# A change to a kernel

A Trainium2 kernel in raw Bass. Each change is traced through the code before it is run; then its result is given, and at the end why.

## The inputs

From the reference program:

~~~python
kernel_name = 'mk_adj_preln_d1_adj_r2_7d6f76'
_drawn_inputs = setup_inputs
def setup_inputs(seed: int=0):
    np.random.seed(seed)
    _w = jnp.asarray
    def _rec_inputs():
        import jax
        import jax.numpy as jnp
        _gk = jax.random.key(seed)
        x = -0.0005963 + 1.001 * jax.random.normal(jax.random.fold_in(_gk, 1), (64, 128, 384), jnp.float32)
        _a = jax.random.bernoulli(jax.random.fold_in(_gk, 2), 0.03125, (64, 128, 128))
        adj = _a
        return (x, adj)
    x, adj = _rec_inputs()
    def _L0_gnn_setup():
        import jax, jax.numpy as jnp
        import numpy as np
        ATT_HEAD = 12
        IN_DIM = 384
        OUT_DIM = IN_DIM // ATT_HEAD
        LEAKY_ALPHA = 0.2
        B, N = (8, 256)
        key = jax.random.key(seed)
        ks = jax.random.split(key, 8)
        feat_in = jax.random.normal(ks[0], (B, N, IN_DIM), dtype=jnp.float32)
        adj = jax.random.randint(ks[1], (B, N, N), 0, 2) > 0
        lim_W = float(np.sqrt(6.0 / (IN_DIM + OUT_DIM)))
        W = jax.random.uniform(ks[2], (ATT_HEAD, IN_DIM, OUT_DIM), minval=-lim_W, maxval=lim_W, dtype=jnp.float32)
        b = jnp.zeros((OUT_DIM,), dtype=jnp.float32)
        lim_w = float(np.sqrt(6.0 / (OUT_DIM + 1)))
        w_src = jax.random.uniform(ks[3], (ATT_HEAD, OUT_DIM, 1), minval=-lim_w, maxval=lim_w, dtype=jnp.float32)
        w_dst = jax.random.uniform(ks[4], (ATT_HEAD, OUT_DIM, 1), minval=-lim_w, maxval=lim_w, dtype=jnp.float32)
        std_H = float(np.sqrt(2.0 / (IN_DIM + IN_DIM)))
        H_w = jax.random.normal(ks[5], (IN_DIM, IN_DIM), dtype=jnp.float32) * std_H
        H_b = jax.random.normal(ks[6], (IN_DIM,), dtype=jnp.float32) * 0.01
        return {'feat_in': feat_in, 'adj': adj, 'W': W, 'b': b, 'w_src': w_src, 'w_dst': w_dst, 'H_w': H_w, 'H_b': H_b}
    _L0_gnn_all = _L0_gnn_setup()
    _L0_gnn_in = {k: v for k, v in _L0_gnn_all.items() if k in ('W', 'b', 'w_src', 'w_dst', 'H_w', 'H_b')}
    del _L0_gnn_all
    return {'x': x, 'adj': adj, 'L0_gnn_W': _L0_gnn_in['W'], 'L0_gnn_b': _L0_gnn_in['b'], 'L0_gnn_w_src': _L0_gnn_in['w_src'], 'L0_gnn_w_dst': _L0_gnn_in['w_dst'], 'L0_gnn_H_w': _L0_gnn_in['H_w'], 'L0_gnn_H_b': _L0_gnn_in['H_b']}
def setup_inputs(seed=0):
    import zlib
    import numpy as np
    out = dict(_drawn_inputs(seed))
    spreads = {'L0_gnn_b': (0.0, 0.1)}
    factors = {'L0_gnn_w_src': 3.24, 'L0_gnn_H_b': 34.149}
    for name, (base, spread) in spreads.items():
        noise = np.random.default_rng([zlib.crc32(name.encode()), seed]).standard_normal(out[name].shape)
        drawn = base * np.exp(spread * noise) if base else spread * noise
        out[name] = jnp.asarray(drawn.astype(out[name].dtype))
    for name, factor in factors.items():
        out[name] = (out[name] * factor).astype(out[name].dtype)
    return out
~~~

## The kernel

This version passes the check below. Parts that the changes do not touch are left out, as marked.

~~~python
from contextlib import ExitStack
import concourse.bass as bass
from concourse import mybir
F32 = mybir.dt.float32
BF16 = mybir.dt.bfloat16
F16 = mybir.dt.float16
ALU = mybir.AluOpType
ACT = mybir.ActivationFunctionType
AX = mybir.AxisListType
P = 128
NB = 64
D = 384
H = 12
E = D // H
KC = D // P
DG = 4
# ... lines 17 to 23 stand in the diff
UNITS = H // UG
SLOTS = 9
NK = 4 * H
EXW = NK + 1
W_, Q_, R_, U_ = (slice(i * H, (i + 1) * H) for i in range(4))
WS = 64.0
CAP = 1e13
DEG = -200.0
def build(nc, x, adjT, W, b, w_src, w_dst, HwT, H_b, out):
    with ExitStack() as ctx:
        def sb(name, shape, dt=F32):
            return ctx.enter_context(nc.sbuf_tensor(name, shape, dt))
        def bank(name):
            return ctx.enter_context(nc.psum_tensor(name, [P, 512], F32))
        def sem(name):
            return ctx.enter_context(nc.semaphore(name))
        W_sb = sb("W_sb", [P, 2, KC, D])
        W_hi = sb("W_hi", [P, 2, KC, D], F16)
        W_lo = sb("W_lo", [P, 2, KC, D], F16)
        ident = sb("ident", [P, P])
        ident_bf = sb("ident_bf", [P, P], BF16)
        ones_bf = sb("ones_bf", [P, P], BF16)
        deg_bf = sb("deg_bf", [P, 1], BF16)
        head_rows = sb("head_rows", [P, UG])
        minus_half = sb("minus_half", [P, 1])
        minus_one = sb("minus_one", [P, 1])
        dst_cols = sb("dst_cols", [P, KC * H])
        src_cols = sb("src_cols", [P, KC * H])
        proj = sb("proj", [P, KC, NK])
        BW = NK + 2 * D
        bias_row = sb("bias_row", [1, BW])
        bias_rest = sb("bias_rest", [1, BW])
        bias_part = sb("bias_part", [1, 3, BW], BF16)
        bias_tab = sb("bias_tab", [P, BW], BF16)
        warm = sb("warm", [P, 1])
        dst_row = sb("dst_row", [1, D])
        b_row = sb("b_row", [1, E])
        D_row = sb("D_row", [1, H])
        x_in = sb("x_in", [P, RING, D])
        adj_in = sb("adj_in", [P, RING, P], adjT.dtype)
        adj_bf = sb("adj_bf", [P, RING, P], BF16)
        adj_m = sb("adj_m", [P, RING, P])
        bn6 = sb("bn6", [P, 2, 6])
        mv = sb("mv", [P, RING, 2])
        veps = sb("veps", [P, RING, 1])
        rstd = sb("rstd", [P, RING, 1])
        nbias = sb("nbias", [P, RING, 1])
        h = sb("h", [P, RING, D])
        xh = sb("xh", [P, RING, D])
        hT_hi = sb("hT_hi", [P, 2, D], F16)
        hT_lo = sb("hT_lo", [P, 2, D], F16)
        th = sb("th", [P, 2, D])
        thT = sb("thT", [P, 2, D])
        gate = sb("gate", [P, RING, D])
        ex = sb("ex", [P, RING, EXW])
        uhv = sb("uhv", [P, RING, H * (E + 1)])
        Ew = sb("Ew", [P, UNITS, UG * P])
        rden = sb("rden", [P, H])
        f1 = sb("f1", [P, 2, D])
        ef = sb("ef", [P, 2, D])
        o_sb = sb("o_sb", [P, RING, D])
        rest = sb("rest", [P, 3, GB * H])
        parts = sb("parts", [P, 3, 3, GB * H], BF16)
        ind12 = sb("ind12", [P, GB * H], BF16)
        vtab = sb("vtab", [P, GB * P], BF16)
        rtab = sb("rtab", [P, GB * P], BF16)
        vT = sb("vT", [P, 2, UG, GB * P], BF16)
        rT = sb("rT", [P, 2, GB * P], BF16)
        ps_T = bank("ps_T")
        ps_hv = [bank("ps_hv0"), bank("ps_hv1")]
        ps_g = bank("ps_g")
        ps_m = bank("ps_m")
        ps_X = [bank("ps_X0"), bank("ps_X1")]
        ps_o = bank("ps_o")
        deg_ps = ps_m[:, P:P + GB * P]
        tab_ps = deg_ps.bitcast(BF16)
        pool_passed = sem("pool_passed")
        dve_passed = sem("dve_passed")
        sp_passed = sem("sp_passed")
        x_here = [sem("x_here0"), sem("x_here1")]
# ... lines 104 to 114 left out
        bn_done = sem("bn_done")
        stats_done = sem("stats_done")
        pool_step = sem("pool_step")
        norm_ready = sem("norm_ready")
        h_ready = sem("h_ready")
        xh_ready = sem("xh_ready")
        hT_made = sem("hT_made")
        hi_ready = sem("hi_ready")
        lo_ready = sem("lo_ready")
        w_hi_ready = sem("w_hi_ready")
        w_lo_ready = sem("w_lo_ready")
        hv_made = sem("hv_made")
        th_ready = sem("th_ready")
        gate_made = sem("gate_made")
        gate_ready = sem("gate_ready")
        thT_made = sem("thT_made")
        thT_ready = sem("thT_ready")
        sd_made = sem("sd_made")
        ex_ready = sem("ex_ready")
        hvb_made = sem("hvb_made")
        uhv_ready = sem("uhv_ready")
        ucol_ready = sem("ucol_ready")
        adj_cast = sem("adj_cast")
        deg_made = sem("deg_made")
        adj_ready = sem("adj_ready")
        r_capped = sem("r_capped")
        r_ready = sem("r_ready")
        tab_step = sem("tab_step")
        tab_ready = sem("tab_ready")
        tabT_made = sem("tabT_made")
        tabT_ready = sem("tabT_ready")
        X_made = sem("X_made")
        E_ready = sem("E_ready")
        o_made = sem("o_made")
        den_ready = sem("den_ready")
        f_ready = sem("f_ready")
        ef_ready = sem("ef_ready")
        mix_step = sem("mix_step")
# ... lines 153 to 158 stand in the diff
            eng.sem_inc(passed, 1)
# ... lines 160 to 174 stand in the diff
        NQ = NB // DG
        block = ctx.enter_context(nc.Block())
        @block.sync
        def _(sp):
            def load(q, par, n):
                need(sp, xh_ready, n - RING)
                if not isinstance(q, int):
                    settle(sp, sp_passed)
                need(sp, adj_cast, (q - 1) * (DG // GB))
                if not isinstance(q, int):
                    settle(sp, sp_passed)
                g = slice(par * DG, par * DG + DG)
                sp.dma_start(x_in[:, g, :], x_v[q]).then_inc(x_here[par], 16)
                sp.dma_start(adj_in[:, g, :], a_v[q]).then_inc(adj_here[par], 16)
            def store(q, par, n):
                sp.wait_ge(o_ready, n)
                settle(sp, sp_passed)
                g = slice(par * DG, par * DG + DG)
                sp.dma_start(o_v[q], o_sb[:, g, :]).then_inc(stored[par], 16)
            load(0, 0, DG)
            for t in range(KC):
                sp.dma_start(W_sb[:, 0, t, :], W[t * P:(t + 1) * P, :]).then_inc(weights_here, 16)
                sp.dma_start(W_sb[:, 1, t, :], HwT[t * P:(t + 1) * P, :]).then_inc(weights_here, 16)
            load(1, 1, 2 * DG)
            sp.wait_ge(bias_parts, 1)
            for p in range(3):
                sp.dma_start(bias_tab[p:p + 1, :], bias_part[:, p, :]).then_inc(biases_here, 16)
            load(2, 0, 3 * DG)
            load(3, 1, 4 * DG)
            with sp.Fori(0, NQ // 2 - 2) as it:
                for par in range(2):
                    store(it * 2 + par, par, (it * 2 + par + 1) * DG)
                    load(it * 2 + par + 4, par, (it * 2 + par + 5) * DG)
            for q in range(NQ - 4, NQ):
                store(q, q % 2, (q + 1) * DG)
            for par in range(2):
                sp.wait_ge(stored[par], 16 * (NQ // 2))
        @block.gpsimd
        def _(pool):
            pool.memset(minus_half[:, :], -0.5).then_inc(const_step, 1)
            pool.memset(ident[:, :], 0.0).then_inc(const_step, 1)
            pool.wait_ge(const_step, 2)
            pool.affine_select(out=ident[:, :], in_=ident[:, :], compare_op=ALU.not_equal, fill=1.0, base=0,
                               pattern=[[-1, P]], channel_multiplier=1).then_inc(idents, 1)
            pool.wait_ge(idents, 1)
# ... lines 220 to 227 stand in the diff
                    need(pool, o_made, (n - RING) * UNITS)
                    settle(pool, pool_passed)
                    pool.tensor_scalar(uhv[:, rl, E:H * (E + 1):E + 1], ex[:, rl, U_], WS, 0.0, ALU.mult,
# ... lines 231 to 247 stand in the diff
                    g = slice(par * GB, par * GB + GB)
                    pool.wait_ge(adj_here[(k + 1) // DG % 2], (it + (k + 1) // RING + 1) * 16)
                    need(pool, adj_ready, q + 1 - GR)
# ... lines 251 to 260 stand in the diff
                def kinds(t):
                    return t.rearrange("p k (b a) -> p k b a", b=GB)
                steps = [q * 4]
                def step(ins):
                    ins.then_inc(tab_step, 1)
                    steps[0] = steps[0] + 1
                    pool.wait_ge(tab_step, steps[0])
                    settle(pool, pool_passed)
                pool.wait_ge(r_ready, q + 1)
                need(pool, tabT_made, q)
                settle(pool, pool_passed)
                for kd in range(3):
                    last = pool.tensor_copy(kinds(parts[:, 0])[:, kd], exg[:, kd])
                step(last)
                for kd in range(3):
                    last = pool.tensor_tensor(kinds(rest)[:, kd], exg[:, kd], kinds(parts[:, 0])[:, kd],
                                              ALU.subtract)
                step(last)
                step(pool.tensor_copy(parts[:, 1], rest[:, :, :]))
                pool.tensor_copy(ind12[:, :].rearrange("p (b a) -> p b a", b=GB),
                                 ex[:, g, NK:NK + 1].broadcast_to((P, GB, H)))
                step(pool.tensor_tensor(parts[:, 2], rest[:, :, :], parts[:, 1], ALU.subtract))
                def table(t):
                    return t[:, :].rearrange("p (c s) -> p c s", s=32)[:, :, 0:UG * SLOTS]\
                        .rearrange("p c (m s) -> p c m s", m=UG)
                def one(p, kd, count):
                    return parts[:, p, kd, :].rearrange("p (c m o) -> p c m o", m=UG, o=1)\
                        .broadcast_to((P, GB * UNITS, UG, count))
                def many(kd, count):
                    return parts[:, 0:count, kd, :].rearrange("p s (c m) -> p c m s", m=UG)
                V, R = table(vtab), table(rtab)
                W, Q, Rr = range(3)
                pool.tensor_copy(V[:, :, :, 0:3], one(0, W, 3))
                pool.tensor_copy(V[:, :, :, 3:5], one(1, W, 2))
                pool.tensor_copy(V[:, :, :, 5:6], one(2, W, 1))
                pool.tensor_copy(V[:, :, :, 6:9], many(Q, 3))
                pool.tensor_copy(R[:, :, :, 0:3], many(Rr, 3))
                pool.tensor_copy(R[:, :, :, 3:5], many(Rr, 2))
                pool.tensor_copy(R[:, :, :, 5:6], one(0, Rr, 1))
                pool.tensor_copy(R[:, :, :, 6:9], ind12[:, :].rearrange("p (c m o) -> p c m o", m=UG, o=1)
                                 .broadcast_to((P, GB * UNITS, UG, 3))).then_inc(tab_ready, 1)
            every_slot(pool, slot)
        @block.scalar
# ... lines 304 to 351 stand in the diff
            act.wait_ge(zeroed, 2)
            for m in range(4):
                for cols, w in ((dst_cols, w_dst), (src_cols, w_src)):
                    act.dma_start(cols[E * m:E * m + E, m:m + 33:16],
                                  w.rearrange("(c m) e o -> m e (c o)", m=4)[m],
                                  allow_slow_non_contiguous=True).then_inc(proj_here, 16)
            act.wait_ge(const_step, 2)
            act.activation(warm[:, :], minus_half[:, :], ACT.Exp)
            def halve():
                act.wait_ge(weights_here, 32 * KC)
                for w in range(2):
                    for c in range(KC):
                        act.mul(W_hi[:, w, c, :], W_sb[:, w, c, :], WS).then_inc(w_hi_ready, 1)
                act.wait_ge(consts, 3)
            every_slot(act, slot, {0: halve})
        @block.vector
        def _(dve):
            dve.memset(dst_cols[:, :], 0.0).then_inc(zeroed, 1)
            dve.memset(src_cols[:, :], 0.0).then_inc(zeroed, 1)
            dve.memset(bias_tab[:, :], 0.0)
            dve.memset(ones_bf[:, :], 1.0)
            dve.memset(minus_one[:, :], -1.0)
            dve.memset(vtab[:, :], 0.0)
            dve.memset(rtab[:, :], 0.0)
            dve.memset(deg_bf[:, :], DEG).then_inc(consts, 1)
            def setup():
                dve.wait_ge(idents, 2)
                iv = ident[:, :].rearrange("p (g s) -> p g s", s=32)
                for m in range(UG):
                    last = dve.tensor_reduce(head_rows[:, m:m + 1], iv[:, :, SLOTS * m:SLOTS * m + SLOTS],
                                             AX.XY, ALU.add)
                last.then_inc(consts, 1)
                dve.wait_ge(rows_here, 48)
                dve.tensor_scalar(bias_row[:, NK:NK + D], bias_row[:, NK:NK + D], WS, None, ALU.mult)
                dve.tensor_reduce(D_row[:, :], dst_row[:, :].rearrange("p (a e) -> p a e", e=E), AX.X, ALU.add,
                                  apply_absolute_value=True).then_inc(bias_parts_step, 1)
                dve.tensor_scalar(bias_row[:, NK + D:BW].rearrange("p (a e) -> p a e", e=E),
                                  b_row[:, :].rearrange("p (o e) -> p o e", o=1).broadcast_to((1, H, E)),
                                  1.0, WS, ALU.add, ALU.mult)
                dve.wait_ge(bias_parts_step, 1)
                for cols, scale in ((W_, 1.0 - LEAKY), (Q_, 1.0), (R_, LEAKY - 1.0), (U_, -1.0)):
                    last = dve.tensor_scalar(bias_row[:, cols], D_row[:, :], scale, None, ALU.mult)
                last.then_inc(bias_parts_step, 1)
                dve.wait_ge(bias_parts_step, 2)
                dve.tensor_copy(bias_part[:, 0, :], bias_row[:, :]).then_inc(bias_parts_step, 1)
                dve.wait_ge(bias_parts_step, 3)
                dve.tensor_tensor(bias_rest[:, :], bias_row[:, :], bias_part[:, 0, :], ALU.subtract)\
                    .then_inc(bias_parts_step, 1)
                dve.wait_ge(bias_parts_step, 4)
                dve.tensor_copy(bias_part[:, 1, :], bias_rest[:, :]).then_inc(bias_parts_step, 1)
                dve.wait_ge(bias_parts_step, 5)
                dve.tensor_tensor(bias_part[:, 2, :], bias_rest[:, :], bias_part[:, 1, :], ALU.subtract)\
                    .then_inc(bias_parts, 1)
                dve.wait_ge(proj_here, 128)
                dv = dst_cols[:, :].rearrange("p (c a) -> p c a", a=H)
                sv = src_cols[:, :].rearrange("p (c a) -> p c a", a=H)
                for cols, w, scale in ((W_, dv, LEAKY - 1.0), (Q_, dv, -1.0), (R_, sv, LEAKY - 1.0), (U_, dv, 1.0)):
                    last = dve.tensor_scalar(proj[:, :, cols], w, scale, None, ALU.mult)
                last.then_inc(consts, 1)
            def setup_weights():
                for w in range(2):
                    for c in range(KC):
                        dve.wait_ge(w_hi_ready, KC * w + c + 1)
                        dve.scalar_tensor_tensor(out=W_lo[:, w, c, :], in0=W_sb[:, w, c, :], scalar=WS,
# ... lines 416 to 423 stand in the diff
                    out=Ew[:, u, :].rearrange("p (a i) -> p a i", a=UG),
                    in0=ps_X[u % 2][:, 0:UG * P].rearrange("p (a i) -> p a i", a=UG), scalar=1.0,
                    in1=adj_m[:, rm:rm + 1, :].broadcast_to((P, UG, P)), op0=ALU.max, op1=ALU.mult)\
# ... lines 427 to 466 stand in the diff
                    dve.wait_ge(ex_ready, n)
                    need(dve, o_made, (n - RING) * UNITS)
                    dve.tensor_tensor(
                        uhv[:, rl, :].rearrange("p (a e) -> p a e", a=H)[:, :, 0:E],
                        ps_hv[(k - 1) % 2][:, 0:D].rearrange("p (a e) -> p a e", a=H),
                        ex[:, rl, U_].rearrange("p (a o) -> p a o", o=1).broadcast_to((P, H, E)),
                        ALU.mult).then_inc(uhv_ready, 1)
                if live(c):
# ... lines 475 to 522 stand in the diff
                    last = pe.matmul(ps_X[u % 2][:, a * P:(a + 1) * P], vT[32 * u:32 * u + 32, par, a, cols],
# ... lines 524 to 541 stand in the diff
                hv, g = ps_hv[p0][:, 0:D], ps_g[:, 0:D]
                if live(n):
                    pe.wait_ge(hi_ready, n + 1)
                    need(pe, uhv_ready, n - 1)
# ... lines 546 to 632 stand in the diff
                pe.wait_ge(w_lo_ready, 2 * KC)
            pe.wait_ge(idents, 2)
            every_slot(pe, slot, {0: weights})
def kernel(x, adj, L0_gnn_W, L0_gnn_b, L0_gnn_w_src, L0_gnn_w_dst, L0_gnn_H_w, L0_gnn_H_b):
    import numpy as np
    import concourse.bacc as bacc
    from concourse.bass_utils import run_bass_kernel_spmd
    arrays = {
        "x": np.ascontiguousarray(x),
        "adjT": np.ascontiguousarray(np.transpose(adj, (0, 2, 1))),
        "W": np.ascontiguousarray(np.transpose(L0_gnn_W, (1, 0, 2))).reshape(D, D),
        "b": np.ascontiguousarray(L0_gnn_b),
        "w_src": np.ascontiguousarray(L0_gnn_w_src),
        "w_dst": np.ascontiguousarray(L0_gnn_w_dst),
        "HwT": np.ascontiguousarray(np.transpose(L0_gnn_H_w)),
        "H_b": np.ascontiguousarray(L0_gnn_H_b),
    }
    nc = bacc.Bacc("TRN2", target_bir_lowering=False, num_devices=1)
    args = [nc.dram_tensor(name, a.shape, mybir.dt.from_np(a.dtype), kind="ExternalInput").ap()
# ... lines 652 to 656 left out
~~~

## The check

Each version is built for the chip and then run in the instruction-level simulator with its race detector on. The run must end, and the outputs must be finite and agree with the reference within bounds. A version can fail by a data race, a semaphore race, a deadlock, NaN or inf, wrong values, a read of memory that it has not written, or a refusal by the build. The simulator fills memory that was never written with NaN and refuses most reads of bytes that still belong to an earlier tile.

## Change 1, to the kernel above

~~~diff
--- before.py
+++ after.py
@@ -17,7 +17,9 @@
 GB = 2
 RING = 8
 GR = RING // GB
-LAG = 3
+LAG = 4
+AHEAD = 3
+FIRST = LAG + 1
 EPS = 1e-5
 LEAKY = 0.2
 UG = 3
@@ -153,6 +155,8 @@
         o_ready = sem("o_ready")
         stored = [sem("stored0"), sem("stored1")]
         def need(eng, s, value):
+            if not isinstance(value, int):
+                assert value.min_val > 0
             if not isinstance(value, int) or value > 0:
                 eng.wait_ge(s, value)
         def settle(eng, passed):
@@ -160,15 +164,16 @@
         def live(n):
             return not isinstance(n, int) or 0 <= n < NB
         def every_slot(eng, slot, ahead={}):
-            for k in range(-2, RING):
+            turns = (NB - AHEAD - FIRST) // RING
+            for k in range(-AHEAD, RING + FIRST):
                 if k in ahead:
                     ahead[k]()
                 slot(0, k)
-            with eng.Fori(1, NB // RING - 1) as it:
-                for k in range(RING):
+            with eng.Fori(1, turns) as it:
+                for k in range(FIRST, RING + FIRST):
                     slot(it, k)
-            for k in range(RING + LAG + 1):
-                slot(NB // RING - 1, k)
+            for k in range(FIRST, NB + LAG + 1 - turns * RING):
+                slot(turns, k)
         x_v = x.rearrange("(q b) p d -> q p b d", b=DG)
         a_v = adjT.rearrange("(q b) j i -> q j b i", b=DG)
         o_v = out.rearrange("(q b) p d -> q p b d", b=DG)
@@ -220,8 +225,8 @@
             pool.tensor_copy(ident_bf[:, :], ident[:, :]).then_inc(idents, 1)
             def slot(it, k):
                 n = it * RING + k
-                n1, n2 = n + 1, n + 2
-                r1, r2 = (k + 1) % RING, (k + 2) % RING
+                n1, n2, n3 = n + 1, n + 2, n + 3
+                r2, r3 = (k + 2) % RING, (k + 3) % RING
                 if live(n - 1):
                     rl = (k - 1) % RING
                     pool.wait_ge(ex_ready, n)
@@ -231,17 +236,17 @@
                                        ALU.add).then_inc(ucol_ready, 1)
                 if k % GB == 0 and live(n - GB):
                     tables(it * GR + k // GB - 1, (k // GB - 1) % GR)
-                if live(n2):
-                    pool.wait_ge(stats_done, n2 + 1)
-                    need(pool, h_ready, n2 + 1 - RING)
+                if live(n3):
+                    pool.wait_ge(stats_done, n3 + 1)
+                    need(pool, h_ready, n3 + 1 - RING)
                     settle(pool, pool_passed)
-                    pool.tensor_scalar(veps[:, r2, :], mv[:, r2, 1:2], EPS, None, ALU.add).then_inc(pool_step, 1)
-                    pool.wait_ge(pool_step, n2 * 2 + 1)
-                    pool.tensor_tensor(rstd[:, r2, :], veps[:, r2, :], minus_half[:, :], ALU.pow)\
+                    pool.tensor_scalar(veps[:, r3, :], mv[:, r3, 1:2], EPS, None, ALU.add).then_inc(pool_step, 1)
+                    pool.wait_ge(pool_step, n3 * 2 + 1)
+                    pool.tensor_tensor(rstd[:, r3, :], veps[:, r3, :], minus_half[:, :], ALU.pow)\
                         .then_inc(pool_step, 1)
-                    pool.wait_ge(pool_step, n2 * 2 + 2)
+                    pool.wait_ge(pool_step, n3 * 2 + 2)
                     settle(pool, pool_passed)
-                    pool.tensor_scalar(nbias[:, r2, :], mv[:, r2, 0:1], rstd[:, r2, :], -1.0, ALU.mult,
+                    pool.tensor_scalar(nbias[:, r3, :], mv[:, r3, 0:1], rstd[:, r3, :], -1.0, ALU.mult,
                                        ALU.mult).then_inc(norm_ready, 1)
                 if k % GB == GB - 1 and live(n1):
                     q, par = it * GR + (k + 1) // GB, (k + 1) // GB % GR
@@ -251,10 +256,10 @@
                     need(pool, sd_made, (q + 1 - GR) * GB)
                     settle(pool, pool_passed)
                     pool.tensor_copy(adj_bf[:, g, :], adj_in[:, g, :]).then_inc(adj_cast, 1)
-                if live(n1):
-                    pool.wait_ge(h_ready, n1 + 1)
-                    need(pool, o_ready, n1 + 1 - RING)
-                    pool.tensor_tensor(xh[:, r1, :], x_in[:, r1, :], h[:, r1, :], ALU.add).then_inc(xh_ready, 1)
+                if live(n2):
+                    pool.wait_ge(h_ready, n2 + 1)
+                    need(pool, o_ready, n2 + 1 - RING)
+                    pool.tensor_tensor(xh[:, r2, :], x_in[:, r2, :], h[:, r2, :], ALU.add).then_inc(xh_ready, 1)
             def tables(q, par):
                 g = slice(par * GB, par * GB + GB)
                 exg = ex[:, g, 0:3 * H].rearrange("p b (k a) -> p k b a", k=3)
@@ -304,48 +309,48 @@
         def _(act):
             def slot(it, k):
                 n = it * RING + k
-                n1, c = n + 1, n - LAG - 1
-                r0, r1 = k % RING, (k + 1) % RING
-                if live(c):
-                    p = (k - LAG - 1) % 2
-                    act.wait_ge(f_ready, c + 1)
-                    act.activation(ef[:, p, :], f1[:, p, :], ACT.Exp, bias=minus_one[:, :]).then_inc(ef_ready, 1)
+                n1, n2, m = n + 1, n + 2, n - LAG
+                r0, r2 = k % RING, (k + 2) % RING
                 if live(n):
                     act.wait_ge(hv_made, n + 1)
                     need(act, thT_made, n - 1)
                     act.activation(th[:, k % 2, :], ps_hv[k % 2][:, 0:D], ACT.Tanh, scale=1.0 / WS)\
                         .then_inc(th_ready, 1)
                 if live(n1):
-                    act.wait_ge(norm_ready, n1 + 1)
-                    need(act, mix_step, (n1 - RING) * 3 + 2)
-                    need(act, xh_ready, n1 + 1 - RING)
-                    need(act, hT_made, n1 + 1 - RING)
-                    act.activation(h[:, r1, :], x_in[:, r1, :], ACT.Relu, bias=nbias[:, r1, :],
-                                   scale=rstd[:, r1, :]).then_inc(h_ready, 1)
+                    act.wait_ge(hT_made, n1 + 1)
+                    need(act, gate_made, n1 - 1)
+                    act.copy(hT_hi[:, (k + 1) % 2, :], ps_T[:, 0:D]).then_inc(hi_ready, 1)
+                if live(n2):
+                    act.wait_ge(norm_ready, n2 + 1)
+                    need(act, mix_step, (n2 - RING) * 3 + 2)
+                    need(act, xh_ready, n2 + 1 - RING)
+                    need(act, hT_made, n2 + 1 - RING)
+                    act.activation(h[:, r2, :], x_in[:, r2, :], ACT.Relu, bias=nbias[:, r2, :],
+                                   scale=rstd[:, r2, :]).then_inc(h_ready, 1)
+                if k % GB == 1 and live(n - 1 - GB):
+                    q, par = it * GR + k // GB - 1, (k // GB - 1) % 2
+                    act.wait_ge(tabT_made, q + 1)
+                    need(act, X_made, (q - 1) * GB * UNITS)
+                    for a in range(UG):
+                        act.mul(vT[:, par, a, :], tab_ps[:, 0:GB * P], head_rows[:, a:a + 1])
+                    act.copy(rT[:, par, :], tab_ps[:, GB * P:2 * GB * P]).then_inc(tabT_ready, 1)
                 if live(n):
                     act.wait_ge(thT_made, n + 1)
                     need(act, sd_made, n - 1)
                     act.copy(thT[:, k % 2, :], ps_T[:, 0:D]).then_inc(thT_ready, 1)
+                if live(m):
+                    p = (k - LAG) % 2
+                    act.wait_ge(f_ready, m + 1)
+                    act.activation(ef[:, p, :], f1[:, p, :], ACT.Exp, bias=minus_one[:, :]).then_inc(ef_ready, 1)
+                if live(n):
                     act.wait_ge(gate_made, n + 1)
                     need(act, mix_step, (n - RING) * 3 + 3)
                     act.activation(gate[:, r0, :], ps_g[:, 0:D], ACT.Tanh, scale=0.5 / WS).then_inc(gate_ready, 1)
-                if live(n1):
-                    act.wait_ge(hT_made, n1 + 1)
-                    need(act, gate_made, n1 - 1)
-                    act.copy(hT_hi[:, (k + 1) % 2, :], ps_T[:, 0:D]).then_inc(hi_ready, 1)
-                if live(n):
                     act.wait_ge(sd_made, n + 1)
                     need(act, tab_ready, it * GR + k // GB - GR + 1)
                     need(act, ucol_ready, n + 1 - RING)
                     need(act, uhv_ready, n + 1 - RING)
                     act.activation(ex[:, r0, :], ps_m[:, 0:EXW], ACT.Exp).then_inc(ex_ready, 1)
-                if k % GB == 0 and live(n - GB):
-                    q, par = it * GR + k // GB - 1, (k // GB - 1) % 2
-                    act.wait_ge(tabT_made, q + 1)
-                    need(act, X_made, (q - 1) * GB * UNITS)
-                    for m in range(UG):
-                        act.mul(vT[:, par, m, :], tab_ps[:, 0:GB * P], head_rows[:, m:m + 1])
-                    act.copy(rT[:, par, :], tab_ps[:, GB * P:2 * GB * P]).then_inc(tabT_ready, 1)
             act.dma_start(dst_row[:, :], w_dst.rearrange("a e o -> o (a e)")).then_inc(rows_here, 16)
             act.dma_start(b_row[:, :], b.rearrange("(o e) -> o e", o=1)).then_inc(rows_here, 16)
             act.dma_start(bias_row[:, NK:NK + D], H_b.rearrange("(o e) -> o e", o=1)).then_inc(rows_here, 16)
@@ -416,8 +421,8 @@
                                                  in1=W_hi[:, w, c, :], op0=ALU.mult, op1=ALU.subtract)\
                             .then_inc(w_lo_ready, 1)
             def weigh(it, k, u):
-                m = it * RING + k - LAG
-                rm = (k - LAG) % RING
+                m = it * RING + k
+                rm = k % RING
                 dve.wait_ge(X_made, m * UNITS + u + 1)
                 need(dve, o_made, (m - 1) * UNITS + u + 1)
                 dve.scalar_tensor_tensor(
@@ -427,40 +432,17 @@
                     .then_inc(E_ready, 1)
             def slot(it, k):
                 n = it * RING + k
-                n1, n2, m, c = n + 1, n + 2, n - LAG, n - LAG - 1
-                r2, rc, pc = (k + 2) % RING, (k - LAG - 1) % RING, (k - LAG - 1) % 2
-                ov = ps_o[:, 0:H * (E + 1)].rearrange("p (a e) -> p a e", a=H)
-                if live(c):
-                    dve.wait_ge(o_made, (c + 1) * UNITS)
-                    need(dve, f_ready, c)
-                    dve.reciprocal(rden[:, :].rearrange("p (a o) -> p a o", o=1), ov[:, :, E:E + 1])\
-                        .then_inc(den_ready, 1)
-                if live(c):
-                    dve.wait_ge(den_ready, c + 1)
-                    need(dve, o_ready, c - 1)
-                    dve.tensor_tensor(
-                        f1[:, pc, :].rearrange("p (a e) -> p a e", a=H), ov[:, :, 0:E],
-                        rden[:, :].rearrange("p (a o) -> p a o", o=1).broadcast_to((P, H, E)),
-                        ALU.mult).then_inc(f_ready, 1)
+                n1, n3, m, c = n + 1, n + 3, n - LAG, n - LAG - 1
+                r3, rc, pc, pm = (k + 3) % RING, (k - LAG - 1) % RING, (k - LAG - 1) % 2, (k - LAG) % 2
                 if k % GB == 0 and live(n - 1):
                     q, par = it * GR + k // GB - 1, (k // GB - 1) % GR
-                    g = slice(par * GB, par * GB + GB)
-                    dve.wait_ge(deg_made, q + 1)
-                    need(dve, E_ready, (q + 1 - GR) * GB * UNITS)
-                    dve.scalar_tensor_tensor(out=adj_m[:, g, :],
-                                             in0=deg_ps.rearrange("p (b i) -> p b i", b=GB),
-                                             scalar=0.0, in1=adj_bf[:, g, :], op0=ALU.is_equal, op1=ALU.add)\
-                        .then_inc(adj_ready, 1)
-                if live(n2):
-                    par = (k + 2) // DG % 2
-                    dve.wait_ge(x_here[par], (it + (k + 2) // RING + 1) * 16)
-                    need(dve, stats_done, n2 - 1)
-                    dve.bn_stats(bn6[:, k % 2, :], x_in[:, r2, :]).then_inc(bn_done, 1)
-                if live(m):
-                    if (k - LAG) % GB == 0:
-                        dve.wait_ge(adj_ready, it * GR + (k - LAG) // GB + 1)
-                    weigh(it, k, 0)
-                    weigh(it, k, 1)
+                    r = ex[:, par * GB:par * GB + GB, R_]
+                    ind = ex[:, par * GB:par * GB + GB, NK:NK + 1].broadcast_to((P, GB, H))
+                    dve.wait_ge(ex_ready, n)
+                    dve.tensor_scalar(r, r, CAP, None, ALU.min).then_inc(r_capped, 1)
+                    dve.wait_ge(r_capped, q + 1)
+                    dve.scalar_tensor_tensor(out=r, in0=ind, scalar=0.0, in1=r, op0=ALU.is_equal,
+                                             op1=ALU.mult).then_inc(r_ready, 1)
                 if live(n - 1):
                     rl = (k - 1) % RING
                     dve.wait_ge(hvb_made, n)
@@ -475,48 +457,69 @@
                     dve.wait_ge(ef_ready, c + 1)
                     dve.scalar_tensor_tensor(out=f1[:, pc, :], in0=ef[:, pc, :], scalar=1.0, in1=f1[:, pc, :],
                                              op0=ALU.min, op1=ALU.max).then_inc(mix_step, 1)
-                if live(n2):
-                    dve.wait_ge(bn_done, n2 + 1)
-                    need(dve, norm_ready, n2 + 1 - RING)
-                    settle(dve, dve_passed)
-                    dve.bn_aggr(mv[:, r2, :], bn6[:, k % 2, :]).then_inc(stats_done, 1)
+                if live(m):
+                    weigh(it, k - LAG, 2)
+                    weigh(it, k - LAG, 3)
+                if live(n3):
+                    par = (k + 3) // DG % 2
+                    dve.wait_ge(x_here[par], (it + (k + 3) // RING + 1) * 16)
+                    need(dve, stats_done, n3 - 1)
+                    dve.bn_stats(bn6[:, k % 2, :], x_in[:, r3, :]).then_inc(bn_done, 1)
                 if live(c):
                     dve.wait_ge(mix_step, c * 3 + 1)
                     dve.scalar_tensor_tensor(out=f1[:, pc, :], in0=h[:, rc, :], scalar=1.0, in1=f1[:, pc, :],
                                              op0=ALU.add, op1=ALU.subtract).then_inc(mix_step, 1)
-                if live(m):
-                    weigh(it, k, 2)
-                if live(m):
-                    weigh(it, k, 3)
+                if live(n3):
+                    dve.wait_ge(bn_done, n3 + 1)
+                    need(dve, norm_ready, n3 + 1 - RING)
+                    settle(dve, dve_passed)
+                    dve.bn_aggr(mv[:, r3, :], bn6[:, k % 2, :]).then_inc(stats_done, 1)
+                if live(n1):
+                    p1 = (k + 1) % 2
+                    dve.wait_ge(hi_ready, n1 + 1)
+                    dve.tensor_tensor(hT_lo[:, p1, :], ps_T[:, 0:D], hT_hi[:, p1, :], ALU.subtract)\
+                        .then_inc(lo_ready, 1)
                 if live(c):
                     dve.wait_ge(mix_step, c * 3 + 2)
                     dve.scalar_tensor_tensor(out=f1[:, pc, :], in0=gate[:, rc, :], scalar=1.0, in1=f1[:, pc, :],
                                              op0=ALU.add, op1=ALU.mult).then_inc(mix_step, 1)
+                if k % GB == 0 and live(n - 1):
+                    q, par = it * GR + k // GB - 1, (k // GB - 1) % GR
+                    g = slice(par * GB, par * GB + GB)
+                    dve.wait_ge(deg_made, q + 1)
+                    need(dve, E_ready, (q + 1 - GR) * GB * UNITS)
+                    dve.scalar_tensor_tensor(out=adj_m[:, g, :],
+                                             in0=deg_ps.rearrange("p (b i) -> p b i", b=GB),
+                                             scalar=0.0, in1=adj_bf[:, g, :], op0=ALU.is_equal, op1=ALU.add)\
+                        .then_inc(adj_ready, 1)
                 if live(c):
                     dve.wait_ge(mix_step, c * 3 + 3)
                     need(dve, stored[(k - LAG - 1) // DG % 2], (it + (k - LAG - 1) // RING) * 16)
                     dve.scalar_tensor_tensor(out=o_sb[:, rc, :], in0=f1[:, pc, :], scalar=-0.5,
                                              in1=xh[:, rc, :], op0=ALU.mult, op1=ALU.add).then_inc(o_ready, 1)
-                if k % GB == GB - 1 and live(n):
-                    q, par = it * GR + k // GB, k // GB % GR
-                    r = ex[:, par * GB:par * GB + GB, R_]
-                    ind = ex[:, par * GB:par * GB + GB, NK:NK + 1].broadcast_to((P, GB, H))
-                    dve.wait_ge(ex_ready, n + 1)
-                    dve.tensor_scalar(r, r, CAP, None, ALU.min).then_inc(r_capped, 1)
-                    dve.wait_ge(r_capped, q + 1)
-                    dve.scalar_tensor_tensor(out=r, in0=ind, scalar=0.0, in1=r, op0=ALU.is_equal,
-                                             op1=ALU.mult).then_inc(r_ready, 1)
-                if live(n1):
-                    p1 = (k + 1) % 2
-                    dve.wait_ge(hi_ready, n1 + 1)
-                    dve.tensor_tensor(hT_lo[:, p1, :], ps_T[:, 0:D], hT_hi[:, p1, :], ALU.subtract)\
-                        .then_inc(lo_ready, 1)
+                if live(m):
+                    ov = ps_o[:, 0:H * (E + 1)].rearrange("p (a e) -> p a e", a=H)
+                    dve.wait_ge(o_made, (m + 1) * UNITS)
+                    need(dve, f_ready, m)
+                    dve.reciprocal(rden[:, :].rearrange("p (a o) -> p a o", o=1), ov[:, :, E:E + 1])\
+                        .then_inc(den_ready, 1)
+                    dve.wait_ge(den_ready, m + 1)
+                    need(dve, o_ready, m - 1)
+                    dve.tensor_tensor(
+                        f1[:, pm, :].rearrange("p (a e) -> p a e", a=H), ov[:, :, 0:E],
+                        rden[:, :].rearrange("p (a o) -> p a o", o=1).broadcast_to((P, H, E)),
+                        ALU.mult).then_inc(f_ready, 1)
+                if live(m + 1):
+                    if (k - LAG + 1) % GB == 0:
+                        dve.wait_ge(adj_ready, it * GR + (k - LAG + 1) // GB + 1)
+                    weigh(it, k - LAG + 1, 0)
+                    weigh(it, k - LAG + 1, 1)
             every_slot(dve, slot, {-1: setup, 0: setup_weights})
         @block.tensor
         def _(pe):
             def outer(it, k, u):
-                m = it * RING + k - LAG
-                par, b4 = (k - LAG) // GB % 2, (k - LAG) % GB
+                m = it * RING + k
+                par, b4 = k // GB % 2, k % GB
                 cols = slice(b4 * P, b4 * P + P)
                 need(pe, E_ready, m * UNITS + u - 1)
                 for a in range(UG):
@@ -524,18 +527,22 @@
                                      rT[32 * u:32 * u + 32, par, cols], start=True, stop=True)
                 last.then_inc(X_made, 1)
             def attend(it, k, a):
-                m = it * RING + k - LAG
-                rm, u, pos = (k - LAG) % RING, a // UG, a % UG
+                m = it * RING + k
+                u, pos = a // UG, a % UG
                 cols = slice(a * (E + 1), (a + 1) * (E + 1))
+                if a == 0:
+                    pe.wait_ge(uhv_ready, m + 1)
+                    pe.wait_ge(ucol_ready, m + 1)
+                    need(pe, f_ready, m)
                 if pos == 0:
                     pe.wait_ge(E_ready, m * UNITS + u + 1)
-                last = pe.matmul(ps_o[:, cols], Ew[:, u, pos * P:(pos + 1) * P], uhv[:, rm, cols],
+                last = pe.matmul(ps_o[:, cols], Ew[:, u, pos * P:(pos + 1) * P], uhv[:, k % RING, cols],
                                  start=True, stop=True)
                 if pos == UG - 1:
                     last.then_inc(o_made, 1)
             def slot(it, k):
                 n = it * RING + k
-                n1, m = n + 1, n - LAG
+                n1, m, km = n + 1, n - LAG, k - LAG
                 r0, r1, p0 = k % RING, (k + 1) % RING, k % 2
                 hi = [hT_hi[:, p0, c * P:(c + 1) * P] for c in range(KC)]
                 lo = [hT_lo[:, p0, c * P:(c + 1) * P] for c in range(KC)]
@@ -546,87 +553,90 @@
                     for c in range(KC):
                         pe.matmul(hv, hi[c], W_hi[:, 0, c, :], start=(c == 0), stop=False)
                         pe.matmul(hv, hi[c], W_lo[:, 0, c, :], start=False, stop=False)
+                    pe.wait_ge(lo_ready, n + 1)
+                q = it * GR + k // GB - 1
+                if k % GB == 1 and live(n - 1 - GB):
+                    pe.wait_ge(tab_ready, q + 1)
+                    need(pe, adj_ready, q + 1)
+                    if live(n - 1):
+                        pe.wait_ge(ex_ready, n)
+                    for t, tab in enumerate((vtab, rtab)):
+                        for b4 in range(GB):
+                            last = pe.transpose(tab_ps[:, (t * GB + b4) * P:(t * GB + b4 + 1) * P],
+                                                tab[:, b4 * P:(b4 + 1) * P], ident_bf[:, :])
+                    last.then_inc(tabT_made, 1)
+                if k % GB == 0 and live(n - GB):
+                    par = (k // GB - 1) % GR
+                    pe.wait_ge(adj_cast, q + 1)
+                    need(pe, tabT_ready, q)
+                    pe.wait_ge(ex_ready, n)
+                    pe.matmul(deg_ps, ones_bf[:, :], adj_bf[:, par * GB:par * GB + GB, :]
+                              .rearrange("p b i -> p (b i)"), start=True, stop=True).then_inc(deg_made, 1)
                 if live(m):
-                    if (k - LAG) % GB == 0:
-                        pe.wait_ge(tabT_ready, it * GR + (k - LAG) // GB + 1)
-                    outer(it, k, 0)
-                    outer(it, k, 1)
-                if live(n):
-                    pe.wait_ge(lo_ready, n + 1)
-                    for c in range(KC):
+                    outer(it, km, 2)
+                    outer(it, km, 3)
+                for c in range(KC):
+                    if live(n):
                         last = pe.matmul(hv, lo[c], W_hi[:, 0, c, :], start=False, stop=(c == KC - 1))
-                    last.then_inc(hv_made, 1)
+                        if c == KC - 1:
+                            last.then_inc(hv_made, 1)
+                    if live(m):
+                        attend(it, km, c)
                 if live(n):
                     need(pe, gate_ready, n)
                     pe.matmul(g, ones_bf[:, :], bias_tab[:, NK:NK + D], start=True, stop=False)
-                if live(m):
-                    pe.wait_ge(uhv_ready, m + 1)
-                    pe.wait_ge(ucol_ready, m + 1)
-                    need(pe, f_ready, m)
+                if live(n1):
+                    pe.wait_ge(h_ready, n1 + 1)
+                    need(pe, thT_ready, n)
+                    for c in range(KC):
+                        last = pe.transpose(ps_T[:, c * P:(c + 1) * P], h[:, r1, c * P:(c + 1) * P], ident[:, :])
+                    last.then_inc(hT_made, 1)
                 for c in range(KC):
                     if live(n):
                         pe.matmul(g, hi[c], W_hi[:, 1, c, :], start=False, stop=False)
                     if live(m):
-                        attend(it, k, 2 * c)
+                        attend(it, km, UG + 2 * c)
                     if live(n):
                         pe.matmul(g, hi[c], W_lo[:, 1, c, :], start=False, stop=False)
                     if live(m):
-                        attend(it, k, 2 * c + 1)
-                if live(m):
-                    outer(it, k, 2)
-                    outer(it, k, 3)
+                        attend(it, km, UG + 2 * c + 1)
                 if live(n):
                     pe.wait_ge(th_ready, n + 1)
+                    if live(n1):
+                        pe.wait_ge(lo_ready, n1 + 1)
                 for c in range(KC):
                     if live(n):
                         last = pe.transpose(ps_T[:, c * P:(c + 1) * P], th[:, p0, c * P:(c + 1) * P], ident[:, :])
                         if c == KC - 1:
                             last.then_inc(thT_made, 1)
                     if live(m):
-                        attend(it, k, 2 * UG + c)
-                for c in range(KC):
-                    if live(n):
-                        last = pe.matmul(g, lo[c], W_hi[:, 1, c, :], start=False, stop=(c == KC - 1))
-                        if c == KC - 1:
-                            last.then_inc(gate_made, 1)
-                    if live(m):
-                        attend(it, k, 3 * UG + c)
-                if k % GB == 0 and live(n - GB):
-                    q = it * GR + k // GB - 1
-                    pe.wait_ge(tab_ready, q + 1)
-                    need(pe, adj_ready, q + 1)
-                    for t, tab in enumerate((vtab, rtab)):
-                        for b4 in range(GB):
-                            last = pe.transpose(tab_ps[:, (t * GB + b4) * P:(t * GB + b4 + 1) * P],
-                                                tab[:, b4 * P:(b4 + 1) * P], ident_bf[:, :])
-                    last.then_inc(tabT_made, 1)
-                if k % GB == 1 and live(n):
-                    par = k // GB % GR
-                    pe.wait_ge(adj_cast, it * GR + k // GB + 1)
-                    need(pe, tabT_ready, it * GR + k // GB)
-                    pe.matmul(deg_ps, ones_bf[:, :], adj_bf[:, par * GB:par * GB + GB, :]
-                              .rearrange("p b i -> p (b i)"), start=True, stop=True).then_inc(deg_made, 1)
+                        attend(it, km, 3 * UG + c)
+                if live(m + 1):
+                    if (km + 1) % GB == 0:
+                        pe.wait_ge(tabT_ready, it * GR + (km + 1) // GB + 1)
+                    outer(it, km + 1, 0)
+                    outer(it, km + 1, 1)
                 if live(n):
+                    pe.matmul(g, lo[0], W_hi[:, 1, 0, :], start=False, stop=False)
+                    pe.matmul(g, lo[1], W_hi[:, 1, 1, :], start=False, stop=False)
                     pe.wait_ge(thT_ready, n + 1)
                     need(pe, ex_ready, n)
-                if live(n1):
-                    pe.wait_ge(h_ready, n1 + 1)
-                for c in range(KC):
-                    if live(n1):
-                        last = pe.transpose(ps_T[:, c * P:(c + 1) * P], h[:, r1, c * P:(c + 1) * P], ident[:, :])
-                        if c == KC - 1:
-                            last.then_inc(hT_made, 1)
-                    if live(n):
-                        pe.matmul(ps_m[:, 0:NK], thT[:, p0, c * P:(c + 1) * P], proj[:, c, :],
-                                  start=(c == 0), stop=False)
-                if live(n):
+                    if k % GB == 0:
+                        need(pe, adj_ready, it * GR + k // GB)
+                    else:
+                        need(pe, tabT_ready, it * GR + k // GB)
+                    tc = [thT[:, p0, c * P:(c + 1) * P] for c in range(KC)]
+                    pe.matmul(ps_m[:, 0:NK], tc[0], proj[:, 0, :], start=True, stop=False)
+                    pe.matmul(g, lo[2], W_hi[:, 1, 2, :], start=False, stop=True).then_inc(gate_made, 1)
+                    pe.matmul(ps_m[:, 0:NK], tc[1], proj[:, 1, :], start=False, stop=False)
+                    pe.matmul(hv, ones_bf[:, :], bias_tab[:, NK + D:BW], start=False, stop=True,
+                              skip_group_check=True).then_inc(hvb_made, 1)
+                    pe.matmul(ps_m[:, 0:NK], tc[2], proj[:, 2, :], start=False, stop=False)
                     pe.matmul(ps_m[:, 0:NK], ones_bf[:, :], bias_tab[:, 0:NK], start=False, stop=True)
                     if k % GB == 0:
                         pe.wait_ge(adj_cast, it * GR + k // GB + 1)
                     pe.matmul(ps_m[:, NK:EXW], adj_bf[:, r0, :], deg_bf[:, :], start=True, stop=True)\
                         .then_inc(sd_made, 1)
-                    pe.matmul(hv, ones_bf[:, :], bias_tab[:, NK + D:BW], start=False, stop=True,
-                              skip_group_check=True).then_inc(hvb_made, 1)
             def weights():
                 pe.wait_ge(consts, 3)
                 pe.wait_ge(biases_here, 48)
~~~

### Trace

1. Hunks in order.
 - Constants: `LAG = 4`, `AHEAD = 3`, `FIRST = 5`.
 - `need` gains `assert value.min_val > 0`.
 - `every_slot`: new peel, loop and tail.
 - Pool: norm moves to n+3, `xh` to n+2.
 - ACT: `hT_hi` copy, `h` (now n+2), `vT`/`rT`, `thT`, `ef` (now n-4) are reordered.
 - DVE: `weigh` takes an absolute k; capping, statistics, `weigh`, `adj_m`, `rden` and `f1` move.
 - PE: order changes over ps_hv, ps_m, ps_X, ps_o, ps_T, ps_g; new waits on `ex_ready`, `adj_ready`, `tabT_ready`, `lo_ready`.

2. Trip counts. `turns = (64-3-5)//8 = 7`. The peel covers n = -3..12, the loop it=1..6 with k=5..12 covers 13..60, and the tail `slot(7, k)`, k=5..12, covers 61..68. No slot is skipped or doubled. In the loop n+3 is at most 63 and c=n-5 at least 8, so `live` being true for symbolic n is correct. The last c is 68-5=63.

3. Could the assert fire? Smallest symbolic values: `stored` gives (it+(k-5)//8)*16, at least 16. `tab_ready` gives 4+2-4+1=3. DVE `E_ready` at k=6 gives (6+1-4)*8=24. Pool `adj_ready` gives 4. The sync loop at it=0 gives `xh_ready` 20-8=12 and `adj_cast` 6. All are positive.

4. Indices with k up to 12. `(k+3)//DG%2` with count `it+(k+3)//RING+1` equals (n+3)//8+1 loads of that half. `par = k//GB % 2` in `outer`, `k % RING` in `attend` and `weigh` wrap correctly. Negative k in the peel is guarded by `live`.

5. ps_m is one bank with three tenants. Is every handover ordered?
 - Even n: deg for q=n/2-1 waits `tabT_ready` q and `ex_ready` n, so ACT has finished both earlier reads. Then sd(n) waits `adj_ready` n/2 = q+1, the DVE read of that deg.
 - Odd n: the table transposes, q=(n-1)/2-1, wait `adj_ready` q+1 and `ex_ready` n. Then sd(n) waits `tabT_ready` (n-1)/2 = q+1.
 - n=2: adj_ready 1; n=3: tabT_ready 1. At n=65 the `ex_ready` wait is skipped, but PE waited for 64 at n=64.
 Each start in the bank comes when no ps_m group is open: the three thT matmuls and the bias close before `NK:EXW`.

6. ps_T. PE in slot n writes hT(n+1) after `thT_ready` n, then th(n) after `lo_ready` n+2. DVE `hT_lo` waits `hi_ready`, so ACT and DVE do not meet in the bank. ACT `thT` follows `thT_made`. At n=63 there is no hT(64), and `lo_ready` 64 was met at the slot's start.

7. ps_hv. The bias matmul now precedes the last sd matmuls. Can it hit ACT's tanh read? `pe.wait_ge(th_ready, n + 1)` stands before the th transposes, hence before it. No later start touched that bank, so its accumulation bits remain set. DVE waits `hvb_made` n; hv(n+1) waits `uhv_ready` n.

8. `hT_hi`/`hT_lo` halves. The copy for n+1 replaces n-1 and needs `gate_made` n. `gate_made` now rides on `lo[2]`, the last reader of both halves; PE matmuls complete in program order by the Trainium skill's TensorE page. DVE's overwrite of `hT_lo` follows through `hi_ready`.

9. ps_g: `need(pe, gate_ready, n)` frees it. ps_X: outer(m,2) needs E_ready 4m+1, outer(m,3) 4m+2, outer(m+1,0) 4m+3, outer(m+1,1) 4m+4; each count is the weigh that read the same bank two units earlier. ps_o: a==0 needs `f_ready` m, which comes after both DVE reads of m-1. The attend indices are 0-2, 3-8, 9-11: twelve, with four `o_made` increments.

10. `Ew[u]`: `weigh` needs `o_made` (m-1)*4+u+1, the attend of the previous batch. `vT`, q=(n-3)/2: X_made (q-1)*8 covers all of table q-2. `adj_m`: E_ready (q-3)*8 covers group q-4.

11. `f1`, `ef`, `rden`. f(m) is made late in slot m+4; ACT `ef(m)` waits `f_ready` m+1; mix steps run in slot m+5 after `ef_ready`. f1's parity is reused after `o_ready` m-1. ef(m) overwrites ef(m-2), read in DVE slot m+3, before f(m) on the same strict FIFO queue and closed by `f_ready`.

12. `gate` and `xh` have no printed direct wait in the mix. gate(c) precedes ef(c) on ACT's FIFO, and `ef_ready` c+1 covers it. xh(c) is in Pool slot c-2; ucol(c), slot c+1, feeds `ucol_ready`, then PE, then `o_made`, then DVE. The skill's GPSIMD page warns that Pool cores do not hold each other back, but an increment means all eight are done, and Pool's slot c-1 `h_ready` chain leaves xh(c) before it: `xh_ready` is counted in order too.

13. Ring reuse. h(n+2) needs mix (n-6)*3+2, `xh_ready` and `hT_made` n-5. ex(n) needs tables n//2-3, ucol and uhv n-7; DVE capping precedes tables through `r_ready`. mv needs `norm_ready` n3-7; rstd/nbias need `h_ready` n3-7; bn6 needs `stats_done` n3-1. Each covers the tenant eight (or two) back.

14. Deadlock within slot n? PE gives hv_made, then hT(n+1) from h made in ACT slot n-1. ACT: tanh, `hT_hi`(n+1), h(n+2) from Pool slot n-1. DVE: capping from ex(n-1), uhv, mix from ef(n-5) in ACT slot n-1, weigh 2 and 3 from PE's early outers, `hT_lo`, `adj_m` from early deg. PE then passes `lo_ready`, finishes attend 9-11, and gives o_made. DVE then gives f_ready, ACT ef, while PE continues on `tabT_ready`, which ACT raises before `ef`. PE's gate_made needs `adj_ready`, ahead of f in DVE. No cycle.

15. Start and input supply. Slot -3 makes stats(0), -2 h(0), -1 hT(0). `setup` at DVE -1 and `weights` at PE 0 need nothing later: the `bias_tab` loads precede any blocked load. PE slot -1 uses only ident. Load 4 needs o_ready 4 (slot 8), xh_ready 12 (slot 9), adj_cast 6 (slot 9), while x(16) is first read in slot 13.

16. Tail: deg and capping for q=31 at n=64, transposes and `vT` at 65, outer(63,0) at n=66, ef(63) and f(63) at 67, o(63) at 68. Sync's final stores are satisfied.

17. Operand forms are only moved, not new. The riskiest new access is the deg/table/sd sharing of ps_m, closed by the even/odd `adj_ready`/`tabT_ready` waits and `ex_ready`. No fault was found; the forecast is a pass.

Verdict before the run: it passes the check (chance of passing: 88 in 100).

### Result

The version passed the check.

## Why change 1 passed

A near version failed with a data race:

~~~text
PsumBankConflict: PSUM bank conflict (core 0): Activation READ(ps_m) and the earlier PE WRITE(ps_m) both use PSUM bank 4, partitions 0-31, and nothing orders them: the earlier instruction is PE instruction #66 and engine Activation is only synchronized with PE instructions through #65.
Prior Instruction I-3239 :  PE Matmult wait:S[adj_cast]>=1 out=[dt.float32@ps_m_set+128:[[512, 128], [1, 256]]] in=[dt.bfloat16@adj_bf_set:[[1024, 128], [1, 256]], dt.bfloat16@ones_bf_set:[[128, 128], [1, 128]]] start_tensor_calc=True stop_tensor_calc=True tile_size=(128, 128) tile_position=(0, 0)  update:S[deg_made]++1
[cut]
~~~

From that version to this one:

~~~diff
--- before.py
+++ after.py
@@ -555,4 +555,22 @@
                         pe.matmul(hv, hi[c], W_lo[:, 0, c, :], start=False, stop=False)
                     pe.wait_ge(lo_ready, n + 1)
+                q = it * GR + k // GB - 1
+                if k % GB == 1 and live(n - 1 - GB):
+                    pe.wait_ge(tab_ready, q + 1)
+                    need(pe, adj_ready, q + 1)
+                    if live(n - 1):
+                        pe.wait_ge(ex_ready, n)
+                    for t, tab in enumerate((vtab, rtab)):
+                        for b4 in range(GB):
+                            last = pe.transpose(tab_ps[:, (t * GB + b4) * P:(t * GB + b4 + 1) * P],
+                                                tab[:, b4 * P:(b4 + 1) * P], ident_bf[:, :])
+                    last.then_inc(tabT_made, 1)
+                if k % GB == 0 and live(n - GB):
+                    par = (k // GB - 1) % GR
+                    pe.wait_ge(adj_cast, q + 1)
+                    need(pe, tabT_ready, q)
+                    pe.wait_ge(ex_ready, n)
+                    pe.matmul(deg_ps, ones_bf[:, :], adj_bf[:, par * GB:par * GB + GB, :]
+                              .rearrange("p b i -> p (b i)"), start=True, stop=True).then_inc(deg_made, 1)
                 if live(m):
                     outer(it, km, 2)
@@ -604,4 +622,8 @@
                     pe.wait_ge(thT_ready, n + 1)
                     need(pe, ex_ready, n)
+                    if k % GB == 0:
+                        need(pe, adj_ready, it * GR + k // GB)
+                    else:
+                        need(pe, tabT_ready, it * GR + k // GB)
                     tc = [thT[:, p0, c * P:(c + 1) * P] for c in range(KC)]
                     pe.matmul(ps_m[:, 0:NK], tc[0], proj[:, 0, :], start=True, stop=False)
@@ -616,19 +638,4 @@
                     pe.matmul(ps_m[:, NK:EXW], adj_bf[:, r0, :], deg_bf[:, :], start=True, stop=True)\
                         .then_inc(sd_made, 1)
-                if k % GB == 0 and live(n - GB):
-                    q = it * GR + k // GB - 1
-                    pe.wait_ge(tab_ready, q + 1)
-                    need(pe, adj_ready, q + 1)
-                    for t, tab in enumerate((vtab, rtab)):
-                        for b4 in range(GB):
-                            last = pe.transpose(tab_ps[:, (t * GB + b4) * P:(t * GB + b4 + 1) * P],
-                                                tab[:, b4 * P:(b4 + 1) * P], ident_bf[:, :])
-                    last.then_inc(tabT_made, 1)
-                if k % GB == 1 and live(n):
-                    par = k // GB % GR
-                    pe.wait_ge(adj_cast, it * GR + k // GB + 1)
-                    need(pe, tabT_ready, it * GR + k // GB)
-                    pe.matmul(deg_ps, ones_bf[:, :], adj_bf[:, par * GB:par * GB + GB, :]
-                              .rearrange("p b i -> p (b i)"), start=True, stop=True).then_inc(deg_made, 1)
             def weights():
                 pe.wait_ge(consts, 3)
~~~

The riskiest place is bank `ps_m`, shared by the logits, the deg sums and the table transposes. The one PE semaphore printed with ACT's `ex` read is `sd_made`, at n+1, so a later PE write into the bank needs its own ordering against that read.

In the near version the deg matmul stood after `.then_inc(sd_made, 1)`, waiting for `adj_cast` and `tabT_ready` but not `ex_ready`. The message shows this at its first trip: the instruction with `adj_cast` >= 1 and `deg_made`++ is PE #66, while Activation is synchronized only through #65. The ACT reader is likely `ex(1)`, released by `sd_made` 2. The table transposes behind `sd_made` had the same gap on even slots (not run separately).

Here deg for q=0 is issued early in slot 2, behind `pe.wait_ge(ex_ready, n)` with value 2, so `ex(0)` and `ex(1)` are done. The next `ex` read waits for `sd_made` 3, which PE raises after deg. `need(pe, adj_ready, ...)`, value 1, keeps sd(2) behind DVE's deg read; on odd slots `tabT_ready` does so for ACT's table reads.

The kernel before the change issued deg before the sd group of its slot, so `sd_made` covered it, and the `th_ready` wait put it behind the previous `ex` on ACT.

The rule, that two engines must not use one bank and quadrant unordered, is in the message and in the Trainium skill's PSUM page.

On a chip. No chip run of this version is shown, and a pass in the simulator leaves that open.

The trace in hindsight. The forecast was right. Step 5 decided it: it names `ex_ready` n for deg and the alternating `adj_ready`/`tabT_ready` waits, and its counts recompute correctly.

Step 12 is partly false: "Pool's slot c-1 `h_ready` chain leaves xh(c) before it". That slot waits for `h_ready` c+2, and `h(c+1)` needs only `xh_ready` c-6, so xh(c) is not covered. What covers it is `ucol_ready`: ucol(c) is issued after xh(c), each Pool core keeps its own order on the same partitions, and the count reaches DVE through PE and `o_made`.

The pass bears out, for the simulator only, step 14's finding that there is no deadlock.

To carry over. When a matmul or transpose into a shared PSUM bank is moved past the increment that releases another engine's read of that bank, check that a wait ahead of it covers that read's completion, as `ex_ready` does here, and that the next group in the bank waits for the moved write's reader.
